# A change to a kernel

A Trainium2 kernel in Tile. Each change is traced through the code before it is run; then its result is given, and at the end why.

## The inputs

From the reference program:

~~~python
kernel_name = 'mk_adaln_ffn_d1_seqx_r2_2e9d1d'
~~~

The reference program's inputs, by name, type and shape:

~~~text
x: float32 [8, 512, 2048]
itok_B_0_23: int32 [8]
L0_cond_W: float32 [2048, 2048]
L0_cond_b: float32 [2048]
L0_cond_lora_As: float32 [32, 2048, 16]
L0_cond_lora_Bs: float32 [32, 16, 2048]
L0_ffn_route_w: float32 [8, 2048]
L0_ffn_A: float32 [8, 16, 2048]
L0_ffn_Bw: float32 [8, 2048, 16]
~~~

## The kernel

This version passes the check below.

~~~python
from contextlib import ExitStack
import concourse.bass as bass
import concourse.tile as tile
from concourse import mybir
from concourse.bass import ds, ts
from concourse.masks import make_identity
from concourse._compat import with_exitstack
F32 = mybir.dt.float32
I32 = mybir.dt.int32
ALU = mybir.AluOpType
AX = mybir.AxisListType
COND_SCALING = 2.0
@with_exitstack
def kernel_body(
    ctx: ExitStack,
    tc: tile.TileContext,
    x: bass.AP,
    itok: bass.AP,
    w: bass.AP,
    bias: bass.AP,
    cond_a: bass.AP,
    cond_b: bass.AP,
    proj: bass.AP,
    ffn_b: bass.AP,
    out: bass.AP,
):
    nc = tc.nc
    P = 128
    Q = 32
    NQ = P // Q
    B, T, D = x.shape
    DO = w.shape[0]
    NP = proj.shape[1]
    ER = ffn_b.shape[0]
    E = NP - ER
    R = ER // E
    NJ = D // P
    NO = DO // P
    DQ = D // NQ
    TPB = T // P
    NT = B * TPB
    TPU = 2
    NU = NT // TPU
    XB = 5
    HJ = NJ // 2
    HN = D // 512 // 2
    assert B * R == P and ER == P and DO == D and B == 2 * NQ
    const = ctx.enter_context(tc.tile_pool(name="const", bufs=1))
    xpool = ctx.enter_context(tc.tile_pool(name="xpool", bufs=1))
    qpool = ctx.enter_context(tc.tile_pool(name="qpool", bufs=2))
    tpool = ctx.enter_context(tc.tile_pool(name="tpool", bufs=3))
    small = ctx.enter_context(tc.tile_pool(name="small", bufs=2))
    wctx = ctx.enter_context(ExitStack())
    wpool = wctx.enter_context(tc.tile_pool(name="wpool", bufs=1))
    ps_s = ctx.enter_context(tc.tile_pool(name="ps_s", bufs=1, space=bass.MemoryType.PSUM))
    ps_c = wctx.enter_context(tc.tile_pool(name="ps_c", bufs=1, space=bass.MemoryType.PSUM))
    ctx.enter_context(tc.manual_schedule())
    warm = const.tile([P, P], F32, name="warm")
    nc.vector.memset(warm, 1.0)
    warm_a = const.tile([P, 2], F32, name="warm_a")
    nc.vector.memset(warm_a[:, :1], 1.0)
    it_i = const.tile([P, B], I32, name="it_i")
    pj = wpool.tile([P, NO, NP], F32, name="pj")
    proj_v = proj.rearrange("(c p) e -> p c e", p=P)
    def load_pj(c0, c1, eng=nc.sync):
        eng.dma_start(out=pj[:, c0:c1, :], in_=proj_v[:, c0:c1, :])
    w_tiles = []
    def load_w(oc):
        wt = wpool.tile([P, D], F32, tag="w", bufs=4, name=f"w_{oc}")
        nc.sync.dma_start(out=wt, in_=w[ts(oc, P), :])
        w_tiles.append(wt)
    load_pj(0, 1, nc.scalar)
    load_w(0)
    load_w(1)
    load_pj(3, 5)
    load_w(2)
    load_pj(5, 8)
    load_w(3)
    x_tiles = {}
    xpools = {k: xpool for k in range(3)}
    def load_x(u):
        xt = xpools[u % XB].tile([P, TPU, D], F32, tag=f"x{u % XB}", name=f"x_{u}")
        for k in range(TPU):
            b, r = divmod(TPU * u + k, TPB)
            nc.sync.dma_start(out=xt[:, k, :], in_=x[b, ts(r, P), :])
        x_tiles[u] = xt
    ident = const.tile([P, P], F32, name="ident")
    make_identity(nc, ident)
    nc.scalar.copy(warm_a[:, 1:2], warm_a[:, :1])
    load_pj(1, 3, nc.scalar)
    pm = ps_s.tile([P, TPU, 512], F32, tag="s", name="pm")
    for _ in range(12):
        nc.tensor.matmul(pm[:, 0, :P], warm, warm, start=True, stop=True)
    own_i = const.tile([P, B], I32, name="own_i")
    nc.gpsimd.iota(own_i, pattern=[[-R, B]], base=0, channel_multiplier=1)
    rank_i = const.tile([P, E], I32, name="rank_i")
    nc.gpsimd.iota(rank_i, pattern=[[-1, E]], base=E, channel_multiplier=0)
    own = const.tile([P, B], F32, name="own")
    nc.vector.tensor_copy(own, own_i)
    ge0 = const.tile([P, B], F32, name="ge0")
    nc.vector.tensor_scalar(ge0, own, 0.0, None, ALU.is_ge)
    mask = const.tile([P, B], F32, name="mask")
    nc.vector.tensor_scalar(mask, own, float(R - 1), None, ALU.is_le)
    nc.vector.tensor_tensor(mask, mask, ge0, ALU.mult)
    rank = const.tile([P, E], F32, name="rank")
    nc.vector.tensor_copy(rank, rank_i)
    ad_b = tpool.tile([P, NJ, P], F32, tag="t", name="ad_b").rearrange("p j a -> p (j a)")
    ad_ar = qpool.tile([P, 2, D], F32, tag="q", name="ad_ar")[:, 0, :]
    fb = const.tile([P, D], F32, name="fb")
    bias_o = const.tile([P, NO], F32, name="bias_o")
    brow_f = const.tile([P, 1], F32, name="brow_f")
    def load_adapters_b():
        it_f = const.tile([P, B], F32, name="it_f")
        nc.vector.tensor_scalar(it_f, it_i, float(R), None, ALU.mult)
        row_f = const.tile([P, B], F32, name="row_f")
        nc.vector.tensor_tensor(row_f, it_f, own, ALU.add)
        nc.vector.tensor_tensor(row_f, row_f, mask, ALU.mult)
        nc.vector.tensor_reduce(brow_f, row_f, AX.X, ALU.add)
        brow_i = const.tile([P, 1], I32, name="brow_i")
        nc.vector.tensor_copy(brow_i, brow_f)
        nc.gpsimd.indirect_dma_start(
            out=ad_b,
            out_offset=None,
            in_=cond_b,
            in_offset=bass.IndirectOffsetOnAxis(ap=brow_i, axis=0),
        )
    def load_adapters_a():
        arow_i = const.tile([P, 1], I32, name="arow_i")
        nc.vector.tensor_copy(arow_i, brow_f)
        nc.gpsimd.indirect_dma_start(
            out=ad_ar,
            out_offset=None,
            in_=cond_a,
            in_offset=bass.IndirectOffsetOnAxis(ap=arow_i, axis=0),
        )
    half = const.tile([P, 2], F32, name="half")
    def fill_constants():
        nc.vector.tensor_reduce(
            half, mask.rearrange("p (k h) -> p h k", h=2), AX.X, ALU.add
        )
        nc.vector.tensor_scalar(half, half, COND_SCALING, None, ALU.mult)
    JC = NJ * 3 // 4
    parts = (JC, NJ - JC)
    def at(j):
        q, n = divmod(j, NQ)
        return (1, q) if n == 3 else (0, 3 * q + n)
    HQ = NQ // 2
    bank_js = {}
    for q in range(NQ):
        bank_js[q] = [NQ * q + n for n in range(3)]
        if q % HQ == HQ - 1:
            bank_js[NQ + q // HQ] = [NQ * (q - 1) + 3, NQ * q + 3]
    cs = [const.tile([P, n, NP], F32, name=f"c_{n}") for n in parts]
    ms = {0: [const.tile([P, n, NP], F32, name=f"m0_{n}") for n in parts]}
    ad_q = const.tile([P, NQ, 5, P], F32, name="ad_q")
    def spread_a(q, k, copy):
        src = ad_ar[ts(k, Q), :].rearrange("p (i j a) -> p j i a", i=NQ, a=Q)
        dst = ad_q[ts(q, Q), k].rearrange("p j (i a) -> p j i a", a=Q)
        copy(dst[:, :NQ], src[:, ts(q, NQ)])
        if k == 0 and q % HQ == 0:
            copy(dst[:, NQ:], src[:, ds(NQ * (q + 2) - 1, 1)])
    bq = tpool.tile([P, NQ, DQ], F32, tag="t", name="bq")
    ad_bT = tpool.tile([P, NJ, P], F32, tag="t", name="ad_bT")
    g4 = const.tile([P, B, NP], F32, name="g4")
    c0b = const.tile([P, NP], F32, name="c0b")
    GRP = 512 // NP
    def turn(dst, src, h):
        nc.vector.transpose(
            dst[:, ts(h, HJ), :].rearrange("p j (g t) -> p g j t", t=Q),
            src.rearrange("p g (j a) -> p g j a", a=Q)[:, :, ts(h, HJ), :],
        )
    xq_tiles = {}
    moves = [(g, i) for i in range(NQ) for g in range(NQ)]
    def shuffle(u, ms, copy):
        if not ms:
            return
        if u not in xq_tiles:
            xq_tiles[u] = qpool.tile([P, TPU, NQ, DQ], F32, tag="q", name=f"xq_{u}")
        for g, i in ms:
            copy(xq_tiles[u][ts(i, Q), :, g, :], x_tiles[u][ts(g, Q), :, ts(i, DQ)])
    xT_tiles = {}
    def turn_x(t, h):
        if t >= NT:
            return
        if h == 0:
            xT_tiles[t] = tpool.tile([P, NJ, P], F32, tag="t", name=f"xT_{t}")
        u, k = divmod(t, TPU)
        turn(xT_tiles[t], xq_tiles[u][:, k], h)
    pcs = [ps_c.tile([P, GRP, NP], F32, name=f"pc_{z}") for z in range(len(bank_js))]
    wv_tiles = {}
    def chunk_w(oc):
        copies = (nc.scalar.copy, nc.vector.tensor_copy)
        wv = [
            wpool.tile([P, HJ, P], F32, tag=f"wv{h}", bufs=2, name=f"wv{h}_{oc}")
            for h in range(2)
        ]
        wr = w_tiles[oc].rearrange("p (i j a) -> p j i a", i=NQ, a=Q)
        for h in range(2):
            wv_tiles[oc, h] = wv[h]
            dst = wv[h].rearrange("p j (i a) -> p j i a", a=Q)
            n = HJ // 2 if oc == 0 else HJ
            for k in range(HJ // n):
                copy = copies[1 - k] if oc == 0 else copies[h]
                copy(dst[:, ts(k, n)], wr[:, ds(h * HJ + k * n, n)])
        if oc + 4 < NO:
            if oc in (2, 3):
                load_pj(4 * oc, 4 * oc + 4)
            load_w(oc + 4)
    def place(m, js):
        part, n = at(js[0])
        return m[part][:, ds(n, len(js)), :]
    def fold_w(oc, within=None):
        for k, (z, js) in enumerate(bank_js.items()):
            for n, j in enumerate(js):
                nc.tensor.matmul(
                    pcs[z][:, n, :],
                    wv_tiles[oc, j // HJ][:, j % HJ, :],
                    pj[:, oc, :],
                    start=(oc == 0 and n == 0),
                    stop=(oc == NO - 1),
                    skip_group_check=True,
                )
            if oc == NO - 1:
                nc.scalar.copy(place(cs, js), pcs[z][:, : len(js), :])
            if k == 2 and within:
                within()
    bp = wpool.tile([P, NP], F32, name="bp")
    def fold_bias(js):
        for j in js:
            if j == 0:
                nc.vector.tensor_scalar(bp, pj[:, 0, :], bias_o[:, :1], None, ALU.mult)
            else:
                nc.vector.scalar_tensor_tensor(
                    bp, pj[:, j, :], bias_o[:, j : j + 1], bp, ALU.mult, ALU.add
                )
    def spread_b(ms, copy):
        for g, i in ms:
            src = ad_b[ts(g, Q), :].rearrange("p (c i a) -> p c i a", i=NQ, a=Q)
            copy(bq[ts(i, Q), g].rearrange("p (c a) -> p c a", a=Q), src[:, :, i, :])
    def project_bias():
        pb = pm[:, 1, :NP]
        nc.tensor.matmul(pb, warm, bp, start=True, stop=True)
        nc.vector.tensor_copy(c0b, pb)
    pg = pm[:, 0, :NP]
    def project_adapters():
        for j in range(NO):
            nc.tensor.matmul(
                pg, ad_bT[:, j, :], pj[:, j, :], start=(j == 0), stop=(j == NO - 1)
            )
    def spread_g(ks):
        for k in ks:
            for q in range(NQ):
                nc.vector.tensor_tensor(
                    g4[ts(q, Q), 2 * k : 2 * k + 2, :],
                    pg[ts(k, Q), :].unsqueeze(1).to_broadcast([Q, 2, NP]),
                    half[ts(k, Q), :].unsqueeze(2).to_broadcast([Q, 2, NP]),
                    ALU.mult,
                )
    def adapter_product(b, out, q, n, start=True):
        nc.tensor.matmul(
            out,
            ad_q[ts(q, Q), b // 2, n, :],
            g4[ts(q, Q), b, :],
            start=start,
            stop=True,
            skip_group_check=not start,
            tile_position=(q * Q, 0),
        )
    def first_products():
        for n in range(3):
            for q in range(NQ):
                adapter_product(0, pcs[q][:, n, :], q, n, start=False)
        for n in range(2):
            for k in range(2):
                adapter_product(0, pcs[NQ + k][:, n, :], k * HQ, 3 + n, start=False)
        for z in range(NQ + 2):
            js = bank_js[z]
            (nc.scalar.copy if z % 2 else nc.vector.tensor_copy)(
                place(ms[0], js), pcs[z][:, : len(js), :]
            )
    chunk_w(0)
    for oc in range(NO):
        if oc + 1 < NO:
            chunk_w(oc + 1)
        if oc in (12, 13):
            spread_g((2 * (oc - 12), 2 * (oc - 12) + 1))
        fold_w(
            oc,
            project_bias if oc == 13 else None,
        )
        if oc == 1:
            nc.scalar.dma_start(out=it_i, in_=itok.to_broadcast([P, B]))
        if oc == 2:
            fill_constants()
        if oc == 3:
            nc.vector.memset(bias_o, 0.0)
            nc.gpsimd.dma_start(out=bias_o, in_=bias)
        if oc == 4:
            load_adapters_b()
        if oc == 6:
            load_adapters_a()
        if oc == 7:
            fold_bias(range(HJ))
        if oc == 8:
            load_x(0)
            for k in range(NQ):
                for q in range(3):
                    spread_a(q, k, nc.gpsimd.tensor_copy)
            shuffle(0, moves[6:], nc.gpsimd.tensor_copy)
        if oc in (8, 9):
            ms_b = moves[oc % 2 :: 2]
            spread_b(ms_b[:2], nc.scalar.copy)
            spread_b(ms_b[2:], nc.vector.tensor_copy)
        if oc in (10, 11):
            turn(ad_bT, bq, oc - 10)
        if oc == 11:
            for k in range(NQ):
                spread_a(3, k, nc.scalar.copy)
            nc.sync.dma_start(out=fb, in_=ffn_b)
            load_x(1)
            load_x(2)
            fold_bias(range(HJ, NJ))
            project_adapters()
        if oc in (12, 13, 14):
            shuffle(0, moves[2 * (oc - 12) : 2 * (oc - 11)], nc.scalar.copy)
        if oc == 14:
            for h in range(2):
                turn_x(0, h)
    first_products()
    wctx.close()
    ps_h = ctx.enter_context(tc.tile_pool(name="ps_h", bufs=1, space=bass.MemoryType.PSUM))
    ps_o = ctx.enter_context(tc.tile_pool(name="ps_o", bufs=2, space=bass.MemoryType.PSUM))
    xpool2 = ctx.enter_context(tc.tile_pool(name="xpool2", bufs=1))
    ms[1] = [xpool2.tile([P, n, NP], F32, name=f"m1_{n}") for n in parts]
    small2 = ctx.enter_context(tc.tile_pool(name="small2", bufs=2))
    xpools.update({k: xpool2 for k in range(3, XB)})
    ph_tiles = {}
    wh_tiles = {}
    wq_tiles = {}
    pw_tiles = {}
    whT_tiles = {}
    po_tiles = {}
    def batch_of(t):
        return t // TPB
    def place_heads(t):
        u, k = divmod(t, TPU)
        if u not in ph_tiles:
            pool, tag = (ps_h, "h") if u % 2 else (ps_s, "s")
            ph_tiles[u] = pool.tile([P, TPU, 512], F32, tag=tag, name=f"ph_{u}")
        return ph_tiles[u][:, k, :]
    def heads(t, j0, j1):
        m = ms[batch_of(t) % 2]
        ph = place_heads(t)[:, :NP]
        for j in range(j0, j1):
            nc.tensor.matmul(
                ph,
                xT_tiles[t][:, j, :],
                place(m, (j,))[:, 0, :],
                start=(j == 0),
                stop=(j == NJ - 1),
                skip_group_check=True,
            )
    def route(ts_):
        n = len(ts_)
        u, k = divmod(ts_[0], TPU)
        ph = ph_tiles[u][:, k : k + n, :NP]
        nc.vector.tensor_tensor(ph, ph, c0b.unsqueeze(1).to_broadcast([P, n, NP]), ALU.add)
        top, win = [
            small.tile([P, TPU], F32, tag=tag, name=f"{tag}_{ts_[0]}")[:, :n]
            for tag in ("top", "win")
        ]
        key = small.tile([P, TPU, E], F32, tag="key", name=f"key_{ts_[0]}")[:, :n, :]
        wh = small2.tile([P, TPU, ER], F32, tag="wh", name=f"wh_{ts_[0]}")[:, :n, :]
        def wide(a):
            return a.unsqueeze(2).to_broadcast([P, n, E])
        nc.vector.tensor_reduce(top, ph[:, :, ER:NP], AX.X, ALU.max)
        nc.vector.tensor_tensor(key, ph[:, :, ER:NP], wide(top), ALU.is_equal)
        nc.vector.tensor_tensor(key, key, rank.unsqueeze(1).to_broadcast([P, n, E]), ALU.mult)
        nc.vector.tensor_reduce(win, key, AX.X, ALU.max)
        nc.vector.tensor_tensor(key, key, wide(win), ALU.is_equal)
        nc.vector.tensor_tensor(key, key, wide(top), ALU.mult)
        nc.vector.tensor_tensor(
            wh.rearrange("p k (e r) -> p k e r", r=R),
            ph[:, :, :ER].rearrange("p k (e r) -> p k e r", r=R),
            key.unsqueeze(3).to_broadcast([P, n, E, R]),
            ALU.mult,
        )
        wh_tiles[ts_[0]] = wh
    def fold_adapter(b, t):
        t0 = t - t % TPU
        lasts = [place_heads(t0 + k)[:, ds(NP + P, NP)] for k in reversed(range(NQ))]
        banks = []
        for k in range(2):
            po = ps_o.tile([P, HN, 512], F32, tag="o", name=f"po_{b}_{k}")
            banks += [
                po[:, n, : GRP * NP].rearrange("p (j e) -> p j e", e=NP) for n in range(HN)
            ]
        for q in reversed(range(NQ)):
            adapter_product(b, lasts[q], q, 3)
        for n in range(3):
            for q in range(NQ):
                adapter_product(b, banks[q][:, n, :], q, n)
        m = ms[b % 2]
        for q in reversed(range(NQ)):
            nc.scalar.copy(m[1][:, q, :], lasts[q])
        for q in range(NQ):
            js = bank_js[q]
            if q < 2:
                nc.vector.tensor_tensor(place(m, js), place(cs, js), banks[q], ALU.add)
            else:
                nc.scalar.copy(place(m, js), banks[q])
    def add_c(b):
        m = ms[b % 2]
        for js in (bank_js[2], bank_js[3]):
            nc.gpsimd.tensor_tensor(place(m, js), place(m, js), place(cs, js), ALU.add)
        nc.gpsimd.tensor_tensor(m[1], m[1], cs[1], ALU.add)
    NS = 8
    groups = [(t,) for t in range(NS)]
    groups += [(t, t + 1) for t in range(NS, NT - TPU, TPU)] + [(NT - 2,), (NT - 1,)]
    groups = {g[-1]: g for g in groups}
    def turn_heads(t):
        pw = place_heads(t + TPU)[:, ds(NP, P)]
        nc.tensor.transpose(pw, wh_tiles.pop(t)[:, 0, :], ident)
        pw_tiles[t] = pw
    def new_whT(g):
        whT = small2.tile([P, TPU, P], F32, tag="whT", bufs=3, name=f"whT_{g[0]}")
        for k, t in enumerate(g):
            whT_tiles[t] = whT[:, k, :]
        return whT[:, : len(g), :]
    def keep_heads(t):
        nc.scalar.copy(new_whT((t,))[:, 0, :], pw_tiles.pop(t))
    def move_heads(g):
        wh = wh_tiles.pop(g[0])
        wq = small2.tile([P, TPU, P], F32, tag="wq", name=f"wq_{g[0]}")[:, : len(g), :]
        for m, (q, i) in enumerate(moves):
            copy = nc.scalar.copy if m % 2 and m > 2 else nc.gpsimd.tensor_copy
            copy(wq[ts(i, Q), :, ts(q, Q)], wh[ts(q, Q), :, ts(i, Q)])
        wq_tiles[g[0]] = wq
    def turn_moved(g):
        whT = new_whT(g)
        nc.vector.transpose(
            whT.rearrange("p k t -> p (k t)"),
            wq_tiles.pop(g[0]).rearrange("p k a -> p (k a)"),
        )
    ends = {
        (NT - 2, 0): (("s", 0, 512), ("s", 1, 512)),
        (NT - 2, 1): (("h", 0, 512), ("h", 1, 512)),
        (NT - 1, 0): (("o", 0, 512), ("o", 1, 512)),
        (NT - 1, 1): (("o", 0, 512), ("o", 1, 256), ("s", 0, 256)),
    }
    def delta(t, h):
        c0 = h * D // 2
        po_tiles[t, h] = pieces = []
        if (t, h) in ends:
            c = c0
            for tag, k, n in ends[t, h]:
                if k == 0:
                    pool = {"s": ps_s, "h": ps_h, "o": ps_o}[tag]
                    pe = pool.tile([P, 2, 512], F32, tag=tag, name=f"pe_{tag}")
                pieces.append((ds(c, n), pe[:, k, :n]))
                c += n
            cuts = pieces
        else:
            po = ps_o.tile([P, HN, 512], F32, tag="o", name=f"po_{t}_{h}")
            cuts = [(ds(c0 + 512 * k, 512), po[:, k, :]) for k in range(HN)]
            pieces.append((ds(c0, D // 2), po.rearrange("p n d -> p (n d)")))
        for cols, part in cuts:
            nc.tensor.matmul(part, whT_tiles[t], fb[:, cols], start=True, stop=True)
    def add_delta(t, h):
        u, k = divmod(t, TPU)
        for m, (cols, part) in enumerate(po_tiles.pop((t, h))):
            xs = x_tiles[u][:, k, cols]
            nc.vector.tensor_tensor(xs, xs, part, ALU.add)
            if (t, h) in ends:
                store(t, cols, nc.scalar if t == NT - 1 and m % 2 else nc.sync)
            elif h == 1:
                store(t, ds(0, D))
    def store(t, cols, eng=nc.sync):
        u, k = divmod(t, TPU)
        b, r = divmod(t, TPB)
        eng.dma_start(out=out[b, ts(r, P), cols], in_=x_tiles[u][:, k, cols])
    def shuffle_slot(n):
        u, k = divmod(n + 6, 4)
        if 0 < u < NU:
            ms = moves[4 * k : 4 * k + 4]
            na = 3 if k == 2 else 2
            shuffle(u, ms[na:], nc.gpsimd.tensor_copy)
            return u, ms[:na]
        return u, ()
    for u in range(3, XB):
        load_x(u)
    for n in (-2, -1):
        shuffle(*shuffle_slot(n), nc.gpsimd.tensor_copy)
    folds = {8 * b + (3 if b else 5): b + 1 for b in range(B - 1)}.get
    adds_c = {8 * b + (5 if b else 6): b + 1 for b in range(B - 1)}.get
    lag, LAG = 3, 6
    due = {}
    done = 0
    for n in range(2 * NT + LAG):
        end = done if folds(n) else max(done, min(n - lag + 1, 2 * NT))
        due[n] = [divmod(p, 2) for p in range(done, end)]
        done = end
        if folds(n):
            lag = min(lag + 1, LAG)
    for n in range(2 * NT + LAG + 1):
        t, h = divmod(n, 2)
        if t < NT:
            heads(t, h * HJ, h * HJ + HJ // 2)
            if n == 3:
                turn_heads(0)
            heads(t, h * HJ + HJ // 2, (h + 1) * HJ)
        for p in due.get(n - 1, ())[-1:]:
            add_delta(*p)
        turn_x(t + 1, h)
        if h == 1 and 0 < t <= NS:
            keep_heads(t - 1)
        if h == 1 and t > NS and t - 1 in groups:
            turn_moved(groups[t - 1])
        if folds(n):
            fold_adapter(folds(n), t)
        if h == 1 and t in groups:
            route(groups[t])
        u, ms_u = shuffle_slot(n)
        shuffle(u, ms_u, nc.gpsimd.tensor_copy if n == 2 else nc.scalar.copy)
        if h == 0 and t > NS and t - 1 in groups:
            move_heads(groups[t - 1])
        if adds_c(n):
            add_c(adds_c(n))
        for p in due.get(n, ())[:-1]:
            delta(*p)
            add_delta(*p)
        for p in due.get(n, ())[-1:]:
            delta(*p)
        if h == 0 and 1 < t <= NS:
            turn_heads(t - 1)
        for q, r in due.get(n - 2, ()):
            u, k = divmod(q, TPU)
            if r == 1 and k == TPU - 1 and u + XB < NU:
                load_x(u + XB)
def kernel(
    x,
    itok_B_0_23,
    L0_cond_W,
    L0_cond_b,
    L0_cond_lora_As,
    L0_cond_lora_Bs,
    L0_ffn_route_w,
    L0_ffn_A,
    L0_ffn_Bw,
):
    import numpy as np
    import concourse.bacc as bacc
    from concourse.bass_utils import run_bass_kernel_spmd
    slots, d, r = L0_cond_lora_As.shape
    e, do, _ = L0_ffn_Bw.shape
    laid = {
        "x": np.asarray(x),
        "itok": np.asarray(itok_B_0_23).reshape(1, -1),
        "w": np.asarray(L0_cond_W),
        "bias": np.asarray(L0_cond_b).reshape(-1, 128).T,
        "cond_a": np.asarray(L0_cond_lora_As).transpose(0, 2, 1).reshape(slots * r, d),
        "cond_b": np.asarray(L0_cond_lora_Bs).reshape(slots * r, -1),
        "proj": np.concatenate(
            [np.asarray(L0_ffn_A).reshape(e * r, -1), np.asarray(L0_ffn_route_w)]
        ).T,
        "ffn_b": np.asarray(L0_ffn_Bw).transpose(0, 2, 1).reshape(e * r, do),
    }
    nc = bacc.Bacc("TRN2", target_bir_lowering=False, num_devices=1)
    arrays, args = {}, []
    for name, a in laid.items():
        a = np.ascontiguousarray(a)
        arrays[f"in_{name}_dram"] = a
        args.append(
            nc.dram_tensor(
                f"in_{name}_dram", a.shape, mybir.dt.from_np(a.dtype), kind="ExternalInput"
            ).ap()
        )
    args.append(nc.dram_tensor("out_0_dram", x.shape, F32, kind="ExternalOutput").ap())
    with tile.TileContext(nc) as tc:
        kernel_body(tc, *args)
    res = run_bass_kernel_spmd(nc, [arrays], core_ids=[0])
    return res.results[0]["out_0_dram"]
~~~

## The check

Each version is built for the chip and then run in the instruction-level simulator with its race detector on. The run must end, and the outputs must be finite and agree with the reference within bounds. A version can fail by a data race, a semaphore race, a deadlock, NaN or inf, wrong values, a read of memory that it has not written, or a refusal by the build. The simulator fills memory that was never written with NaN and refuses most reads of bytes that still belong to an earlier tile. Tile gives a tile its slot at its first write; tiles of one tag take their slots in the order in which the code first writes them, while other ready work may be reordered; a deadlock over slots is found when the kernel is built.

## Change 1, to the kernel above

~~~diff
--- before.py
+++ after.py
@@ -356,9 +356,9 @@
                 ph,
                 xT_tiles[t][:, j, :],
                 place(m, (j,))[:, 0, :],
-                start=(j == 0),
+                start=(False),
+                skip_group_check=True,
                 stop=(j == NJ - 1),
-                skip_group_check=True,
             )
     def route(ts_):
         n = len(ts_)
~~~

### Trace

1. There is one hunk, in `heads`. `start=(j == 0)` becomes `start=(False)`; `skip_group_check=True` only changes place among keyword arguments. It touches the head sums `ph_tiles[u][:, k, :NP]`, in the PSUM banks of tags "s" and "h". No shape, slot, semaphore or operand changes.

2. Sizes. `B == 2 * NQ` gives B=8, so R=16, E=8 and NP=136. The loop constants (`oc in (12, 13, 14)`, folds every 8 steps with two steps per tile) fit NO=NJ=16, D=2048, TPB=4 and NT=32. A [128,2,512] fp32 tile is two 2 KiB banks, so token tile t=2u+k has its own bank k of tag "s" for even u and "h" for odd u. Columns 0..135 hold the heads.

3. Does the build object to a group without a start? The call keeps `skip_group_check=True`, and `adapter_product(..., start=False)` and most matmuls of `fold_w` are already issued without a start. Operands and banks are unchanged. No refusal follows from the printed lines.

4. What does a matmul without the start flag do? The Trainium skill's PSUM page says it adds where the written bit is set and overwrites where it is clear; a start matmul clears the whole bank in the written quadrants. So each head group is right only if something else cleared columns 0..135 of its bank beforehand. That is checked tile by tile.

5. t=0 uses ph_0, bank 0 of "s", previously `pm`. The last TensorE writer there is `project_adapters`, with `pg = pm[:, 0, :NP]` and `start=(j == 0)`. It sets the bits of columns 0..135 on all 128 partitions. Nothing on TensorE touches that bank until `heads(0, ...)`. `first_products` writes `pcs`, which are other banks. VectorE reads of `pg` in `spread_g` leave bits alone. The j=0 matmul therefore adds to the adapter product `pg`, and `route((0,))` uses the wrong sum.

6. t=1 uses bank 1 of the same slot. `project_bias` wrote `pb = pm[:, 1, :NP]` with `start=True`, so those bits are set too. heads(1) adds onto the bias projection, and `route` then adds `c0b`, the same projection, a second time.

7. t=2: is it wrong as well? At n=3 `turn_heads(0)` transposes into `place_heads(2)[:, ds(NP, P)]`, before heads(2) at n=4. Taken as a start write, that clears the bank, leaving columns 0..135 clear, so heads(2) overwrites. `turn_heads(t-1)` at n=2t does the same ahead of heads(t+1), through t+1=9. These tiles come out right.

8. Middle tiles. At n=19 (t=9, t0=8) `fold_adapter` issues `adapter_product(b, lasts[q], q, 3)` with start true into the banks of tiles 8..11. It clears 10 and 11 before their heads, and leaves 8 and 9 clear after theirs, so tiles 12 and 13, which reuse those banks, overwrite as well. The fold at n=27 does so for 12..15. This pattern protects the middle.

9. Last trips. `range(B - 1)` ends with b=6, n=51, t=25, t0=24, covering banks of 24..27. Tiles 28 and 29 reuse the cleared banks of 24 and 25. Tiles 30 and 31 reuse the "h" banks of 26 and 27, whose heads set the bits after that fold; no later fold or transpose clears them, and the "h" use in `ends` comes after heads(30). So heads(30) and heads(31) add onto the finished heads of 26 and 27, `c0b` included.

10. Could this be NaN, or a refused read? The stale bytes were written and finite. They belong to earlier tiles (`pm`, ph_13), but the access is the matmul's own output, with accumulation inside PSUM rather than a read operand. Whether the simulator's ownership check covers that add is not shown; that leaves a refusal as the alternative.

11. Is there an ordering fault? Same instructions, engines and tiles, and the same slot hand-over waits from pm to ph_0. No race or deadlock is added.

12. Weighing: the stale sums at t=0, 1, 30 and 31 are certain on every schedule. They alter both the top score and the expert heads for 512 tokens, which reach `out` through `wh` and `delta`. Finite wrong values are forecast, with a refused stale read as the lesser possibility.

Verdict before the run: it gives wrong values (chance of passing: 4 in 100).

### Result

The version read memory that it had not written, or went out of bounds.

~~~text
RuntimeError: Attempt to read data for psum tensor ph_0_697 (id: 8) accessed memory that's potentially conflicting with
  - pm_105 (line 91, id: 1)
~~~

## Why change 1 failed

Another version passed the same check. Against the failing version (the hunks that bear on the fault; 8 others are left out):

~~~diff
--- before.py
+++ after.py
@@ -356,21 +381,40 @@
                 ph,
                 xT_tiles[t][:, j, :],
                 place(m, (j,))[:, 0, :],
-                start=(False),
-                skip_group_check=True,
+                start=(j == 0),
                 stop=(j == NJ - 1),
             )
+    def route_one(t):
+        ph = place_heads(t)[:, :NP]
+        nc.vector.tensor_tensor(ph, ph, c0b, ALU.add)
+        top = small.tile([P, 1], F32, tag="top", name=f"top_{t}")
+        nc.vector.tensor_reduce(top, ph[:, ER:NP], AX.X, ALU.max)
+        key = small.tile([P, E], F32, tag="key", name=f"key_{t}")
+        nc.vector.scalar_tensor_tensor(key, ph[:, ER:NP], top, rank, ALU.is_equal, ALU.mult)
+        win = small.tile([P, 1], F32, tag="win", name=f"win_{t}")
+        nc.vector.tensor_reduce(win, key, AX.X, ALU.max)
+        rw = small.tile([P, E], F32, tag="rw", name=f"rw_{t}")
+        nc.vector.tensor_scalar(rw, key, win, top, ALU.is_equal, ALU.mult)
+        wh = small2.tile([P, TPU, ER], F32, tag="wh", name=f"wh_{t}")[:, :1, :]
+        nc.vector.tensor_tensor(
+            wh[:, 0, :].rearrange("p (e r) -> p e r", r=R),
+            ph[:, :ER].rearrange("p (e r) -> p e r", r=R),
+            rw.unsqueeze(2).to_broadcast([P, E, R]),
+            ALU.mult,
+        )
+        wh_tiles[t] = wh
     def route(ts_):
+        if len(ts_) == 1:
+            return route_one(ts_[0])
         n = len(ts_)
-        u, k = divmod(ts_[0], TPU)
-        ph = ph_tiles[u][:, k : k + n, :NP]
+        ph = ph_tiles[ts_[0] // TPU,][:, :, :NP]
         nc.vector.tensor_tensor(ph, ph, c0b.unsqueeze(1).to_broadcast([P, n, NP]), ALU.add)
         top, win = [
-            small.tile([P, TPU], F32, tag=tag, name=f"{tag}_{ts_[0]}")[:, :n]
-            for tag in ("top", "win")
+            small.tile([P, TPU], F32, tag=tag, name=f"{tag}_{ts_[0]}")
+            for tag in ("top2", "win2")
         ]
-        key = small.tile([P, TPU, E], F32, tag="key", name=f"key_{ts_[0]}")[:, :n, :]
-        wh = small2.tile([P, TPU, ER], F32, tag="wh", name=f"wh_{ts_[0]}")[:, :n, :]
+        key = small.tile([P, TPU, E], F32, tag="key2", name=f"key_{ts_[0]}")
+        wh = small2.tile([P, TPU, ER], F32, tag="wh", name=f"wh_{ts_[0]}")
         def wide(a):
             return a.unsqueeze(2).to_broadcast([P, n, E])
         nc.vector.tensor_reduce(top, ph[:, :, ER:NP], AX.X, ALU.max)
~~~

The change makes every head matmul `start=(False)`. `ph_0` takes the single slot of tag "s" (`bufs=1`) after `pm`. `project_adapters` had written `pg = pm[:, 0, :NP]`, setting the written bits of columns 0 to 135 of bank 0, and no later matmul clears that bank before `heads(0, ...)`. The first head matmul, j=0, therefore accumulates. An accumulate reads its destination, and those bytes were last written through `pm`; `ph_0` has written nothing. That gives the message: a read for `ph_0` conflicting with `pm`. The message names both tiles but not the instruction; the j=0 matmul is the only access to `ph_0` that fits.

The deciding rule is the Trainium skill's PSUM rule: without the first-matmul flag, a matmul adds where the bit is set and overwrites where it is clear. The stated check supplies the refusal of another tile's bytes.

The repair's return to `start=(j == 0)` cures it, because the bits are cleared and the first product overwrites. The original kernel reuses the same slot and was protected by that same line.

A chip would be harmed: by the PSUM rule tile 0's heads would include the old `pg` sum, with no error raised (not run).

The trace in hindsight. Step 5 reached the cause, naming the j=0 add onto `pg`. Step 10 went wrong: "accumulation inside PSUM rather than a read operand". It treated the add as no read, and so left the ownership check's coverage as "not shown", with a refusal only as the alternative. The stated check refuses most reads of bytes that still belong to an earlier tile, and the add needs the old value of exactly such bytes: `pm` and `ph_0` share tag "s" with `bufs=1`. Step 12 then ranked the finite wrong values above the refusal, although the refusal falls at the first head matmul, before any output exists.

The numbers recount correctly: NP=136, the fold at n=51 covering the banks of tiles 24 to 27, and 4 × 128 = 512 tokens. Step 7 rests on taking the fp32 transpose as a start write, which the printed code does not show; tile 0 does not depend on it. The further stale sums at tiles 1, 30 and 31 were not run; the passing version lacks them, since its heads use `start=(j == 0)`.

To carry over. When a change drops the start flag from a PSUM accumulation group, find who last set the written bits of that bank. If it was an earlier tile of the slot, the bits of the group's columns are still set and the new tile has written nothing there, the first matmul reads that tile's bytes, so expect the ownership check to refuse it before any wrong value is compared.
